# A change to a kernel

A Trainium2 kernel in raw Bass. Each change is traced through the code before it is run; then its result is given, and at the end why.

## The inputs

From the reference program:

~~~python
kernel_name = 'mk_decoder_preln_d1_seqx_r8_5a46d4'
~~~

The reference program's inputs, by name, type and shape:

~~~text
x: float32 [32, 128, 128]
ctx_1024: float32 [32, 128, 128]
L0_attn_W_attn: float32 [384, 128]
L0_attn_b_attn: float32 [384]
L0_attn_W_proj: float32 [128, 128]
L0_attn_b_proj: float32 [128]
L0_xattn_Wk: float32 [128, 128]
L0_xattn_Wv: float32 [128, 128]
L0_xattn_bv: float32 [128]
L0_xattn_Wq: float32 [128, 128]
L0_xattn_bq: float32 [128]
L0_xattn_Wo: float32 [128, 128]
L0_xattn_bo: float32 [128]
L0_ffn_router_w: float32 [8, 128]
L0_ffn_w_gate: float32 [8, 128, 256]
L0_ffn_w_up: float32 [8, 128, 256]
L0_ffn_w_down: float32 [8, 256, 128]
L0_ffn_sw_gate: float32 [128, 256]
L0_ffn_sw_up: float32 [128, 256]
L0_ffn_sw_down: float32 [256, 128]
L0_ffn_gate_w: float32 [1, 128]
~~~

## The kernel

This version passes the check below. Parts that the changes do not touch are left out, as marked.

~~~python
from contextlib import ExitStack
import concourse.bass as bass
from concourse import mybir
fp32 = mybir.dt.float32
fp32r = mybir.dt.float32r
bf16 = mybir.dt.bfloat16
u32 = mybir.dt.uint32
ALU = mybir.AluOpType
ACT = mybir.ActivationFunctionType
AX = mybir.AxisListType
B = 32
T = 128
C = 128
NH = 16
HD = C // NH
GB = 4
NG = B // GB
HJ = 4
NJ = NH // HJ
HR = 3 * HD
KR = HJ * HR
VW = 32
E = 8
FF = 256
NE = E + 1
# ... lines 26 to 32 left out
SPARE = E - 1
XROWS = E * REG + SPARE * T
TRASH = 2 * B * T
RW = 132
RK = 33
# ... lines 38 to 98 stand in the diff
FIRST_SLOT = -max(ahead for _, ahead, _, _ in ORDER)
END_SLOT = B - min(ahead for name, ahead, _, _ in ORDER if name not in LATE)
def timeline(s):
    out = []
    for name, ahead, part, which in ORDER:
        b = s + ahead
        if 0 <= b < LATE.get(name, B) and (which is None or b % GB == which):
            out.append((name, b // GB if name in GROUP_STAGES else b) + (() if part is None else (part,)))
    return out
SHARED = 4
# ... lines 109 to 119 stand in the diff
    for item in [x for s in range(FIRST_SLOT, END_SLOT) for x in timeline(s)]:
        name = item[0]
        if name not in BANK:
            continue
        bank = BANK[name][item[2]] if name == "project" else BANK[name]
        fill[item] = (bank, count[bank])
# ... lines 126 to 131 stand in the diff
    with ctx:
        def sb(name, shape, dt=fp32):
            return ctx.enter_context(nc.sbuf_tensor(name, shape, dt))
        def sem(name):
# ... lines 136 to 162 stand in the diff
        qa = sb("qa", [C, T])
        cm = sb("cm", [T, 2, C])
        xneg = sb("xneg", [T, 1])
# ... lines 166 to 169 left out
        xrow = sb("xrow", [T, 2, 2, GB, RW])
# ... lines 171 to 194 left out
        tab = sb("tab", [T, 4, E])
        tabrow = sb("tabrow", [1, 2, 128], u32)
        padpos = sb("padpos", [T, E], u32)
# ... lines 198 to 213 stand in the diff
        wM = sb("wM", [C, C])
        bqA = sb("bqA", [C, 1])
        bias1 = sb("bias1", [T, C])
        bias2 = sb("bias2", [T, C])
        wd = sb("wd", [128, NE, FT, C])
        flat = probs[:].rearrange("p r h t -> p (r h t)")
        raw = flat[:, 0:12 * C].rearrange("p (k c) -> p k c", c=C)
# ... lines 221 to 228 stand in the diff
        ids = sb("ids", [T, 1], u32)
        ramps = sb("ramps", [T, 32], u32)
        wgs_raw = flat[:, 3072:3072 + 2 * FF]
# ... lines 232 to 244 stand in the diff
        xh = vflat[:, 768:1536].rearrange("p (n f) -> p n f", n=3)
        xhT = flat[:, 3 * FT * 512:3 * FT * 512 + 768].rearrange("p (n f) -> p n f", n=3)
        ybuf = ctx_t
# ... lines 248 to 255 stand in the diff
        ctx_loaded = [sem(f"ctx_loaded{i}") for i in range(4)]
# ... lines 257 to 276 stand in the diff
        rows_copied = sem("rows_copied"); pool_const = sem("pool_const"); padded = sem("padded"); pad_in = sem("pad_in")
        tables = sem("tables"); table_ready = sem("table_ready"); pad_ready = sem("pad_ready")
        tabled = sem("tabled"); route_step = sem("route_step"); consts_cast = sem("consts_cast"); wgs_in = sem("wgs_in")
        wgs_split = sem("wgs_split"); wgu_hi_done = sem("wgu_hi_done"); wgu_split = sem("wgu_split")
        xb_split = sem("xb_split"); xb_hi_done = sem("xb_hi_done")
        gate_done = sem("gate_done"); up_done = sem("up_done"); silu_done = sem("silu_done"); h_ready = sem("h_ready")
        down_done = sem("down_done"); mixed = sem("mixed")
# ... lines 284 to 290 left out
        class Waits:
# ... lines 292 to 294 left out
            def ge(self, s, n):
                if n > self.passed.get(s, 0):
                    self.engine.wait_ge(s, n)
                    self.passed[s] = n
# ... lines 299 to 302 left out
            def bank_filled(self, item):
                bank, n = FILL[item]
                self.ge(filled[bank], n + 1)
                return PM[bank], drained[bank]
            def bank_read(self, item):
                if item[1] < 0:
# ... lines 309 to 314 stand in the diff
                        if name in stages:
                            stages[name](*args)
        def put_bank(item):
            return filled[FILL[item][0]]
        @block.sync
        def _(sp):
            w = Waits(sp)
            sp.dma_start(res[:, 0:GB, :], x[0:GB].rearrange("b t c -> t b c")).then_inc(x_in[0], 16)
            sp.dma_start(wa, W_attn.rearrange("(k p) c -> p k c", p=128)).then_inc(w_in, 16)
            sp.dma_start(cols[:, 0:1], b_attn[2 * C:3 * C].rearrange("(p a) -> p a", a=1)).then_inc(w_in, 16)
            sp.dma_start(cols[:, 1:2], bv.rearrange("(p a) -> p a", a=1)).then_inc(w_in, 16)
            sp.dma_start(cols[:, 2:3], bq.rearrange("(p a) -> p a", a=1)).then_inc(w_in, 16)
# ... lines 327 to 334 stand in the diff
            for e in range(NE):
                sp.dma_start(wd[:, e, :, :], (w_down[e] if e < E else sw_down).rearrange("(k p) c -> p k c", p=128))\
                    .then_inc(wd_in, 16)
            for k, m in enumerate((sw_gate, sw_up)):
                sp.dma_start(wgs_raw[:, k * FF:(k + 1) * FF], m).then_inc(wgs_in, 16)
            def turn_x2(b):
                if b + 4 >= B:
                    return
# ... lines 343 to 371 stand in the diff
                    sp.dma_start(wgu_raw[e // 4][:, e % 4, k * FF:(k + 1) * FF], m).then_inc(wgu_in[e // 4], 16)
            sp.wait_ge(pad_ready, 2)
            for j in range(SPARE):
                sp.dma_start(xs[E * REG + j * T:E * REG + (j + 1) * T, :], padrow[:, E + j, :]).then_inc(pad_in, 16)
            sp.wait_ge(pad_in, 16 * SPARE)
            sp.wait_ge(tables, 1)
            for e in range(E):
                row = sp.value_load(padpos[0:1, e:e + 1], min_val=0, max_val=XROWS - T)
# ... lines 380 to 402 left out
        def _(pool):
            w = Waits(pool)
            steps = [0]
            def step(ins):
                steps[0] += 1
                ins.then_inc(pool_step, 1)
                pool.wait_ge(pool_step, steps[0])
# ... lines 410 to 417 left out
            def const(ins):
                consts[0] += 1
                ins.then_inc(const_ready, 1)
                pool.wait_ge(const_ready, consts[0])
# ... lines 422 to 430 left out
            diagonal(ident16)
            const(pool.memset(causal[:], 0.0))
            const(pool.affine_select(out=causal[:], in_=causal[:], compare_op=ALU.is_ge, fill=MASKED, base=0,
# ... lines 434 to 444 stand in the diff
                                     pattern=[[1, 128]], channel_multiplier=-1))
            const(pool.memset(ones16[:], 1.0))
            const(pool.memset(xrow[:, :, :, :, C + 2:RW], 0.0))
# ... lines 448 to 453 left out
            pool.iota(ramps[:], pattern=[[128, 32]], base=0, channel_multiplier=0).then_inc(const_ready, 1)
            def norm_x(g):
                if g > 0:
                    norm_x_rows(g)
                part = res[:, g * GB:(g + 1) * GB, :]
                w.ge(x_normed, g + 1)
                if g == 0:
# ... lines 461 to 485 stand in the diff
                                   pattern=[[0, HJ], [1, T]], channel_multiplier=-1).then_inc(probs_ready, 1)
            def attn_out(b):
                w.bank_read(("attn_out", b))
                w.bank_read(("xout", b - 4))
# ... lines 490 to 500 stand in the diff
                pool.indirect_dma_start(out=ys, out_offset=bass.IndirectOffsetOnAxis(ap=xload_i[:, i % XL, C + 1:C + 2], axis=0),
                                        in_=ybuf[:, i % 4, :], in_offset=None).then_inc(y_written[i % 4], 16)
            for g in range(NG):
# ... lines 504 to 508 left out
        def _(pe):
            w = Waits(pe)
            pe.wait_ge(const_ready, FIRST_CONSTS)
            pe.wait_ge(w_in, 16 * W_LOADS)
            for k in range(3):
# ... lines 514 to 527 stand in the diff
            pe.matmul(PM[3][:, 2 * C:3 * C], bcol[:, 1, :], woT[:], start=True, stop=False)
            pe.matmul(PM[3][:, 2 * C:3 * C], one_row[:], rows[:, 1, :], start=False, stop=True).then_inc(filled[3], 1)
            def turn_x(g):
                bank = w.bank_free(("turn_x", g))
                w.ge(x_normed, g + 1)
                for u in range(GB):
# ... lines 534 to 577 stand in the diff
                w.bank_read(("project_v", b))
                for j in range(NJ):
                    for i in range(HJ):
                        h = j * HJ + i
                        mm = pe.matmul(bank[VW * i:VW * (i + 1), j * T:(j + 1) * T], vst[:, b % 4, h, :],
                                       probs[:, b % 2, h, :], start=True, stop=True, skip_group_check=True)
                mm.then_inc(put_bank(("values", b)), 1)
            def tall_sums(b):
                bank = w.bank_free(("tall_sums", b))
                w.bank_read(("values", b))
                for j in range(NJ):
                    mm = pe.transpose(bank[:, j * T:(j + 1) * T], yu[:, j * T:(j + 1) * T], ident[:])
                mm.then_inc(put_bank(("tall_sums", b)), 1)
            def turn_y(b):
# ... lines 592 to 640 left out
            def gate_up(g):
# ... lines 642 to 650 left out
                for f in range(FT):
                    w.ge(h_ready, FT * (g - 1) + f + 1)
                    for dst, col, done in ((PS[f], f * 128, gate_done), (PT[f], FF + f * 128, up_done)):
                        for r, (a, m) in enumerate(((wgs_hi, xT_hi), (wgs_hi, xT_lo), (wgs_lo, xT_hi))):
                            mm = pe.matmul(dst[:], a[:, col:col + 128], m[:, k, :], start=(r == 0), stop=(r == 2))
                        mm.then_inc(done, 1)
            def down(g):
# ... lines 658 to 665 left out
                for f in range(FT):
                    for t in range(GB):
                        mm = pe.matmul(PM[g % 2][:, t * C:(t + 1) * C], h_all[:, g % 2, f, t * T:(t + 1) * T],
# ... lines 669 to 675 stand in the diff
            for g in range(1, AHEAD):
                gate_up(g)
                down(g - 1)
            pe.wait_ge(tables, 2)
            for k in range(2):
                mm = pe.matmul(PM[2][0:1, k * 128:(k + 1) * 128], tab[:, 2 + k, 0:1], ident[:], start=True, stop=True)
# ... lines 682 to 739 left out
        def _(act):
# ... lines 741 to 746 left out
            def turn_max(b):
                bank, drain = w.bank_filled(("turn_max", b))
                w.ge(max_placed, 16 * b)
                act.activation(max_rows[:], bank[0:NH, 0:T], ACT.Copy).then_inc(drain, 1)
            def rstd_x(g):
                w.ge(x_stats, g + 1)
                if g == 0:
                    act.wait_ge(const_ready, FIRST_CONSTS)
                act.activation(ln1[:], mv1[:, :, 1], ACT.Ln, bias=eps[:, 0:1]).then_inc(x_ln, 1)
                w.ge(x_ln, g + 1)
# ... lines 757 to 778 stand in the diff
                w.bank_read(("tall_sums", b - 1))
                act.activation(yu[:], bank[:], ACT.Copy).then_inc(drain, 1)
            def turn_y(b):
                bank, drain = w.bank_filled(("turn_y", b))
                w.bank_read(("attn_out", b - 1))
                act.activation(ynT[:], bank[:, 0:T], ACT.Copy).then_inc(drain, 1)
            def rstd_xattn(b):
# ... lines 786 to 789 left out
            def turn_x2(b):
                bank, drain = w.bank_filled(("turn_x2", b))
# ... lines 792 to 815 left out
            def route(g):
                act.wait_ge(centred, g + 1)
                act.activation(mx9[:], mx9[:], ACT.Exp).then_inc(route_exped, 1)
            def split(g):
                w.ge(up_done, FT * (g - 1))
                act.activation(xT_hi[:, g % 2, :], x3T[:, g * GB * T:(g + 1) * GB * T], ACT.Copy).then_inc(xb_hi_done, 1)
            def silus(g):
                for f in range(FT):
                    act.wait_ge(gate_done, FT * g + f + 1)
                    w.ge(h_ready, FT * (g - 1) + f + 1)
                    act.activation(silu[:, f, :], PS[f][:], ACT.Silu).then_inc(silu_done, 1)
            def weights(n):
                for e in (2 * n, 2 * n + 1):
# ... lines 829 to 841 stand in the diff
                    split(g + 2)
            def round_x(i):
                act.wait_ge(xe_turned, i + 1)
                w.ge(xe_gated, i - 3)
                act.activation(xe_hi[:, i % 4, :], PT[i % 2][:, 0:T], ACT.Copy).then_inc(xe_hi_done, 1)
# ... lines 847 to 866 left out
        def _(dve):
            w = Waits(dve)
            steps = [0]
            def step(ins):
                steps[0] += 1
                ins.then_inc(dve_step, 1)
                dve.wait_ge(dve_step, steps[0])
            def group_stats(g):
# ... lines 875 to 878 left out
                for u in range(GB):
                    ins = dve.bn_stats(st1[:, u, :], res[:, g * GB + u, :])
                ins.then_inc(x_part, 1)
                w.ge(x_part, g + 1)
                w.ge(x_normed, g)
                for u in range(GB):
# ... lines 885 to 912 stand in the diff
            dve.tensor_copy(bias1[:], PM[3][:, C:2 * C])
            dve.tensor_copy(bias2[:], PM[3][:, 2 * C:3 * C]).then_inc(drained[3], 1)
            dve.wait_ge(drained[3], 1)
            dve.memset(rsum[:], 0.0).then_inc(setup_done, 1)
            def late_setup():
                dve.wait_ge(const_ready, CONSTS + STORES + ROUTE_CONSTS)
# ... lines 919 to 921 left out
                step(dve.tensor_copy(wgs_hi[:], wgs_raw))
                dve.tensor_tensor(wgs_lo[:], wgs_raw, wgs_hi[:].bitcast(fp32), ALU.subtract).then_inc(wgs_split, 1)
# ... lines 924 to 958 stand in the diff
                heads = bank[:].rearrange("p (h v) -> p h v", v=VW)
                dve.reciprocal(ysum[:].rearrange("p (h a) -> p h a", a=1), heads[:, :, HD:HD + 1]).then_inc(y_inverse, 1)
# ... lines 961 to 967 left out
            def attn_out(b):
                bank, drain = w.bank_filled(("attn_out", b))
# ... lines 970 to 972 left out
                dve.tensor_tensor(x1[:, b % 4, :], bank[:, 0:C], one(b), ALU.add).then_inc(drain, 1)
                w.bank_read(("attn_out", b))
                dve.bn_stats(st2[:], x1[:, b % 4, :]).then_inc(x1_part, 1)
# ... lines 976 to 981 stand in the diff
                dve.reduce_max(xneg[:], bank[:, 0:T], axis=AX.X, negate=True).then_inc(xneg_ready, 1)
            def turn_xprobs(b):
                w.bank_read(("xscores", b))
                dve.reciprocal(xinv[:], xsum[:, b % 2, :]).then_inc(x_inverse, 1)
            def xout(b):
                bank, drain = w.bank_filled(("xout", b))
# ... lines 988 to 1074 left out
            def split(g):
                dve.wait_ge(xb_hi_done, g + 1)
                w.ge(up_done, FT * (g - 1))
                dve.tensor_tensor(xT_lo[:, g % 2, :], x3T[:, g * GB * T:(g + 1) * GB * T], xT_hi[:, g % 2, :].bitcast(fp32), ALU.subtract)\
                    .then_inc(xb_split, 1)
# ... lines 1080 to 1085 left out
            def mix(g):
                dve.wait_ge(down_done, g + 1)
                for t in range(GB):
                    part = res[:, g * GB + t, :]
                    ins = dve.scalar_tensor_tensor(out=part, in0=PM[g % 2][:, t * C:(t + 1) * C], scalar=cwg[:, g * GB + t:g * GB + t + 1],
                                                   in1=part, op0=ALU.mult, op1=ALU.add)
                ins.then_inc(mixed, 1)
            def weights(n):
                for e in (2 * n, 2 * n + 1):
# ... lines 1095 to 1102 stand in the diff
            table()
            for g in range(1, AHEAD):
                if g + 1 <= AHEAD:
# ... lines 1106 to 1174 left out
~~~

## The check

Each version is built for the chip and then run in the instruction-level simulator with its race detector on. The run must end, and the outputs must be finite and agree with the reference within bounds. A version can fail by a data race, a semaphore race, a deadlock, NaN or inf, wrong values, a read of memory that it has not written, or a refusal by the build. The simulator fills memory that was never written with NaN and refuses most reads of bytes that still belong to an earlier tile.

## Change 1, to the kernel above

~~~diff
--- before.py
+++ after.py
@@ -38,61 +38,46 @@
 AHEAD = 3
 XL = 8
 ORDER = [
+    ("turn_ffn", -7, None, None),
+    ("scores", 0, None, None),
+    ("causal", 0, 0, None),
+    ("causal", 0, 1, None),
+    ("causal", 0, 2, None),
+    ("causal", 0, 3, None),
+    ("weights", -35, None, None),
     ("turn_x", 2, None, 0),
-    ("turn_ffn", -7, None, None),
-    ("stacks", 1, None, 0),
+    ("gate_up", -37, None, None),
+    ("turn_y", -3, None, None),
+    ("turn_x2", -4, None, None),
+    ("rstd_ffn", -6, None, None),
     ("rstd_x", 3, None, 0),
-    ("scores_t", -2, 2, None),
-    ("turn_max", -1, None, None),
-    ("scores_t", -2, 3, None),
     ("xscores", -5, None, None),
+    ("project", 2, 0, 0),
+    ("project", 2, 1, 0),
+    ("attn_out", -3, None, None),
+    ("norm_x_stats", 4, None, 0),
+    ("project_v", 1, None, None),
+    ("norm_ffn", -6, None, None),
+    ("norm_x", 3, None, 0),
+    ("route", -11, None, 0),
+    ("rstd_xattn", -3, None, None),
+    ("scores_t", -1, None, None),
+    ("exps", -1, 0, None),
+    ("exps", -1, 1, None),
+    ("exps", -1, 2, None),
+    ("exps", -1, 3, None),
+    ("split", -36, None, None),
+    ("turn_xprobs", -5, None, None),
+    ("norm_xattn", -3, None, None),
+    ("scatter", -13, 0, None),
+    ("scatter", -13, 1, None),
+    ("xproject", -4, None, None),
     ("router", -7, None, None),
-    ("stack_lo", 1, None, 3),
-    ("stack_lo", 1, None, 1),
-    ("stack_lo", 1, None, 2),
-    ("stack_lo", 1, None, 0),
-    ("scores", 0, 0, None),
-    ("project_v", 1, None, 2),
-    ("turn_y", -3, None, None),
-    ("project", 2, 5, 0),
-    ("turn_x2", -4, None, None),
-    ("stacks", 2, None, 3),
-    ("norm_x", 3, None, 0),
-    ("stacks", 2, None, 2),
-    ("project_v", 1, None, 0),
-    ("scores", 0, 1, None),
-    ("project_v", 1, None, 1),
-    ("stacks", 2, None, 1),
-    ("scatter", -12, 0, None),
-    ("rstd_ffn", -6, None, None),
-    ("attn_out", -3, None, None),
-    ("turn_xprobs", -5, None, None),
+    ("turn_max", 0, None, None),
+    ("xout", -5, None, None),
     ("values", -2, None, None),
-    ("project", 2, 1, 0),
-    ("project", 2, 3, 0),
-    ("project_v", 2, None, 3),
-    ("project", 2, 6, 0),
-    ("rstd_xattn", -3, None, None),
-    ("norm_ffn", -6, None, None),
-    ("norm_x_stats", 4, None, 0),
-    ("norm_xattn", -3, None, None),
-    ("scores", 0, 2, None),
-    ("scores", 0, 3, None),
-    ("project", 2, 0, 0),
-    ("xproject", -4, None, None),
-    ("scores_t", -1, 0, None),
-    ("project", 2, 4, 0),
-    ("project", 2, 2, 0),
-    ("project", 2, 7, 0),
-    ("xout", -5, None, None),
-    ("scores_t", -1, 1, None),
     ("tall_sums", -2, None, None),
-    ("scatter", -12, 1, None),
-    ("weights", -35, None, None),
-    ("split", -36, None, None),
-    ("gate_up", -37, None, None),
-    ("route", -11, None, 0),
-    ("ranks", -11, None, 0),
+    ("ranks", -12, None, 0),
 ]
 LATE = {"weights": NJ, "split": 2, "gate_up": 1}
 GROUP_STAGES = ("norm_x_stats", "rstd_x", "norm_x", "turn_x", "project", "route", "ranks")
@@ -109,11 +94,9 @@
 ROUTE_CONSTS = 4 + 2 * E + 4
 CONSTS = 8
 FIRST_CONSTS = 4
-STORES = 3
-W_LOADS = 16
-BANK = {"turn_xprobs": 1, "turn_x": 2, "turn_y": 1, "xproject": 2, "attn_out": 2, "values": 0,
-        "xscores": 2, "turn_ffn": 1, "xout": 3, "turn_max": 3, "project_v": 3, "tall_sums": 0,
-        "router": 1, "turn_x2": 0, "ranks": 0, "project": (0, 1, 1, 3, 3, 3, 2, 2)}
+STORES = 2
+W_LOADS = 15
+BANK = {"turn_xprobs": 3, "turn_x": 2, "turn_y": 1, "xproject": 2, "attn_out": 2, "values": 0, "xscores": 3, "turn_ffn": 1, "xout": 3, "turn_max": 3, "project_v": 1, "tall_sums": 0, "router": 1, "turn_x2": 0, "ranks": 2, "project": (1, 2)}
 SETUP_FILLS = (1, 1, 1, 1)
 def bank_fills():
     count, fill = list(SETUP_FILLS), {}
@@ -126,6 +109,14 @@
         count[bank] += 1
     return fill, count
 FILL, FILLS = bank_fills()
+def scores_before():
+    before, last = {}, None
+    for item in [x for s in range(FIRST_SLOT, END_SLOT) for x in timeline(s)]:
+        if item[0] in ("scores", "scores_t"):
+            before[item] = last
+            last = item
+    return before
+BEFORE = scores_before()
 def build(nc, x, ctx_in, W_attn, b_attn, W_proj, b_proj, Wk, Wv, bv, Wq, bq, Wo, bo, router_w,
           w_gate, w_up, w_down, sw_gate, sw_up, sw_down, gate_w, rope, lo_sign, out):
     ctx = ExitStack()
@@ -136,27 +127,29 @@
             return ctx.enter_context(nc.semaphore(name))
         res = sb("res", [T, B, C])
         x3T = sb("x3T", [C, B * T])
-        t_qk = sb("t_qk", [128, 2 * NJ, GB * T])
-        qk_stack = sb("qk_stack", [128, 4, 2 * NJ, T], fp32r)
+        xn1 = sb("xn1", [T, GB, C])
+        xT = sb("xT", [C, GB * T])
+        qk = sb("qk", [128, 2, 2, GB * T])
+        max_row = sb("max_row", [128, 2, HJ * T], fp32r)
+        one_row4 = sb("one_row4", [128, T], fp32r)
+        xe = sb("xe", [128, 2, 4, T], fp32r)
         wide = sb("wide", [128, 2 * E * 2 * FF], fp32r)
-        q_slots = wide[0:KR + 1, 0:4 * NJ * HJ * T].rearrange("p (r j i t) -> p r j i t", r=4, j=NJ, i=HJ)
+        k_heads = wide[:, 0:2 * HJ * GB * T].bitcast(fp32).rearrange("p (g i t) -> p g i t", g=2, i=HJ)
+        q_heads = wide[:, 2 * HJ * GB * T:].bitcast(fp32).rearrange("p (g i t) -> p g i t", g=2, i=HJ)
         wgu_hi = wide[:, 0:E * 2 * FF].rearrange("p (e f) -> p e f", e=E)
         wgu_lo = wide[:, E * 2 * FF:].rearrange("p (e f) -> p e f", e=E)
-        k_slots = sb("k_slots", [KR, 2, NJ, HJ, T], fp32r)
         negmax = sb("negmax", [T, 2, NH])
         max_rows = sb("max_rows", [NH, T], fp32r)
         probs = sb("probs", [T, 2, NH, T])
         vst = sb("vst", [T, GB, NH, VW])
-        xn1 = sb("xn1", [T, GB, C])
-        xT = sb("xT", [C, GB * T])
+        x1 = sb("x1", [T, 4, C])
+        x1b = sb("x1b", [T, 4, C])
+        yu = sb("yu", [T, NJ * T])
         xT_hi = sb("xT_hi", [C, 2, GB * T], fp32r)
         xT_lo = sb("xT_lo", [C, 2, GB * T], fp32r)
-        yu = sb("yu", [T, NJ * T])
         ysum = sb("ysum", [T, NH])
         yn = sb("yn", [T, C])
         ynT = sb("ynT", [C, T])
-        x1 = sb("x1", [T, 4, C])
-        x1b = sb("x1b", [T, 4, C])
         xn2 = sb("xn2", [T, C])
         ctx_t = sb("ctx_t", [T, 4, C])
         xcT = sb("xcT", [C, 2, 2, T])
@@ -198,16 +191,17 @@
         ident = sb("ident", [128, 128])
         ident16 = sb("ident16", [128, 128], bf16)
         causal = sb("causal", [T, HJ, T], bf16)
-        lo_rows = sb("lo_rows", [KR, 2])
         eps = sb("eps", [T, 1])
-        ropes = sb("ropes", [KR, 2, T])
-        bqk = sb("bqk", [KR, 2 * NJ])
+        ropes = sb("ropes", [128, 2, T])
+        bqk = sb("bqk", [128, 2])
         wr = sb("wr", [NE, C])
         cols = sb("cols", [C, 3])
         rows = sb("rows", [1, 4, C])
+        brow = sb("brow", [1, 2, C])
+        rope4 = sb("rope4", [HD // 2, 2, T])
+        rope_rows = sb("rope_rows", [HD // 2, 128])
         one_row = sb("one_row", [1, 128])
-        wqk_hi = sb("wqk_hi", [C, 2 * NJ, KR], fp32r)
-        wqk_lo = sb("wqk_lo", [C, 2 * NJ, KR], fp32r)
+        wqk = sb("wqk", [C, 2, C])
         wvT = sb("wvT", [C, C]); wpT = sb("wpT", [C, C]); woT = sb("woT", [C, C])
         wrT = sb("wrT", [C, NE])
         wA = sb("wA", [C, C])
@@ -221,8 +215,6 @@
         wa = raw[:, 0:3, :]
         wsq = raw[:, 3:8, :]
         bcol = raw[:, 8:10, :]
-        wqkT = raw[:, 10:12, :]
-        brow = flat[0:1, 12 * C:12 * C + 2 * NJ * KR].rearrange("p (k r) -> p k r", r=KR)
         h_all = flat[:, 0:2 * FT * 512].rearrange("p (r f t) -> p r f t", r=2, f=FT)
         silu = flat[:, 2 * FT * 512:3 * FT * 512].rearrange("p (f t) -> p f t", f=FT)
         kcol = sb("kcol", [T, 1])
@@ -232,13 +224,12 @@
         ramp32 = sb("ramp32", [T, 32])
         ypair = x3T[:].rearrange("p (b c) -> p b c", b=B)
         wgu_raw = [m[:, 0:4 * 2 * FF].rearrange("p (e f) -> p e f", e=4) for m in (vst[:].rearrange("p u h v -> p (u h v)"), flat)]
-        t_flat = t_qk[:].rearrange("p a t -> p (a t)")
-        xload = t_flat[:, 0:XL * RW].rearrange("p (n c) -> p n c", c=RW)
-        xload_i = xload.bitcast(u32)
-        padrow = t_flat[:, XL * RW:(XL + E + SPARE) * RW].rearrange("p (n c) -> p n c", c=RW)
-        padrow_i = padrow.bitcast(u32)
-        xe_hi = qk_stack[:, 0, 0:4, :]
-        xe_lo = qk_stack[:, 0, 4:8, :]
+        xload = sb("xload", [T, XL, RW])
+        xload_i = xload[:].bitcast(u32)
+        padrow = sb("padrow", [T, E + SPARE, RW])
+        padrow_i = padrow[:].bitcast(u32)
+        xe_hi = xe[:, 0]
+        xe_lo = xe[:, 1]
         yload = wide[:, 0:B * 2 * C].bitcast(fp32).rearrange("p (b r) -> p b r", b=B)
         vflat = vst[:].rearrange("p u h v -> p (u h v)")
         xsilu = vflat[:, 0:768].rearrange("p (n f) -> p n f", n=3)
@@ -248,8 +239,8 @@
         cmp32 = vflat[:, 1536:1536 + E * 32].rearrange("p (e k) -> p e k", e=E)
         xs = nc.dram_tensor("xs", (XROWS, RW), fp32).ap()
         ys = nc.dram_tensor("ys", (TRASH + (E + SPARE) * T, C), fp32).ap()
-        PS = [ctx.enter_context(nc.psum_tensor(f"ps_scores{i}", [T, 512], fp32)) for i in range(2)]
-        PT = [ctx.enter_context(nc.psum_tensor(f"ps_scores_t{i}", [T, 512], fp32)) for i in range(2)]
+        SC = [ctx.enter_context(nc.psum_tensor(f"ps_scores{i}", [T, 512], fp32)) for i in range(NJ)]
+        PS, PT = SC[0:2], SC[2:4]
         PM = [ctx.enter_context(nc.psum_tensor(f"ps_shared{i}", [T, 512], fp32)) for i in range(SHARED)]
         x_in = [sem("x_in0"), sem("x_in1")]
         w_in = sem("w_in"); wd_in = sem("wd_in"); wgu_in = [sem("wgu_in0"), sem("wgu_in1")]
@@ -257,20 +248,19 @@
         out_written = sem("out_written")
         filled = [sem(f"bank_filled{i}") for i in range(SHARED)]
         drained = [sem(f"bank_drained{i}") for i in range(SHARED)]
-        const_ready = sem("const_ready"); pool_step = sem("pool_step"); setup_done = sem("setup_done")
-        dve_step = sem("dve_step"); q_cleared = sem("q_cleared"); ones_set = sem("ones_set"); act_step = sem("act_step")
+        const_ready = sem("const_ready"); arranged = sem("arranged"); pool_step = sem("pool_step"); setup_done = sem("setup_done")
+        dve_step = sem("dve_step"); heads_cleared = sem("heads_cleared"); ones_set = sem("ones_set"); act_step = sem("act_step")
         x_stats = sem("x_stats"); x_rstd = sem("x_rstd"); x_centred = sem("x_centred"); x_normed = sem("x_normed")
-        x_part = sem("x_part"); x_ln = sem("x_ln"); xhi_done = sem("xhi_done"); xT_split = sem("xT_split")
+        x_part = sem("x_part"); x_ln = sem("x_ln");
         xbias_added = sem("xbias_added")
-        rounded = sem("rounded"); stacked = sem("stacked");
-        q_slotted = [sem(f"q_slotted{i}") for i in range(4)]; k_slotted = [sem(f"k_slotted{i}") for i in range(4)]
+        k_placed = [sem("k_placed0"), sem("k_placed1")]; q_placed = [sem("q_placed0"), sem("q_placed1")]
         scored = sem("scored"); maxed = sem("maxed"); scored_t = sem("scored_t")
         max_placed = sem("max_placed"); exped = sem("exped"); probs_ready = sem("probs_ready")
         y_inverse = sem("y_inverse")
         x1_part = sem("x1_part"); x1_stats = sem("x1_stats"); x1_ln = sem("x1_ln"); x1_rstd = sem("x1_rstd")
         x1b_ready = sem("x1b_ready"); xn2_ready = sem("xn2_ready"); xneg_ready = sem("xneg_ready")
         x_inverse = sem("x_inverse")
-        x2_part = sem("x2_part"); x2_stats = sem("x2_stats"); x2_ln = sem("x2_ln"); x2_rstd = sem("x2_rstd"); x2_centred = sem("x2_centred")
+        x2_part = sem("x2_part"); x2_stats = sem("x2_stats"); x2_ln = sem("x2_ln"); x2_rstd = sem("x2_rstd");
         xn3_ready = sem("xn3_ready");
         topped = sem("topped"); centred = sem("centred"); route_exped = sem("route_exped")
         ranked = sem("ranked"); routed = sem("routed"); scattered = [[sem(f"scattered{p}{u}") for u in range(GB)] for p in range(2)]
@@ -309,6 +299,10 @@
                     return
                 bank, n = FILL[item]
                 self.ge(drained[bank], n + 1)
+            def scores_free(self, item):
+                if BEFORE[item] is not None:
+                    name, b = BEFORE[item]
+                    self.ge(maxed if name == "scores" else exped, NJ * (b + 1))
             def run(self, stages):
                 for s in range(FIRST_SLOT, END_SLOT):
                     for name, *args in timeline(s):
@@ -327,8 +321,7 @@
             sp.dma_start(rows[:, 0, :], b_proj.rearrange("(a n) -> a n", a=1)).then_inc(w_in, 16)
             sp.dma_start(rows[:, 1, :], bo.rearrange("(a n) -> a n", a=1)).then_inc(w_in, 16)
             sp.dma_start(rows[:, 2:4, :], b_attn[0:2 * C].rearrange("(a k n) -> a k n", a=1, k=2)).then_inc(w_in, 16)
-            sp.dma_start(ropes[:], rope).then_inc(w_in, 16)
-            sp.dma_start(lo_rows[:], lo_sign).then_inc(w_in, 16)
+            sp.dma_start(rope4[:], rope[0:HD // 2]).then_inc(w_in, 16)
             sp.dma_start(res[:, GB:B, :], x[GB:B].rearrange("b t c -> t b c")).then_inc(x_in[1], 16)
             for u in range(4):
                 sp.dma_start(ctx_t[:, u, :], ctx_in[u]).then_inc(ctx_loaded[u], 16)
@@ -343,29 +336,20 @@
                 w.bank_read(("turn_x2", b))
                 sp.dma_start(ctx_t[:, b % 4, :], ctx_in[b + 4])\
                     .then_inc(ctx_loaded[b % 4], 16)
-            def stack_lo(b):
-                w.ge(stacked, b + 1)
-                if b < 4:
-                    sp.wait_ge(const_ready, CONSTS + STORES)
-                    sp.wait_ge(ones_set, 1)
-                w.ge(scored, NJ * (b - 1))
+            def project(g, n):
+                w.bank_read(("project", g, n))
+                if g < 2:
+                    sp.wait_ge(heads_cleared, 2 * g + n + 1)
+                w.ge(scored_t, NJ * GB * (g - 1))
+                heads, placed = ((k_heads, k_placed), (q_heads, q_placed))[n]
                 for i in range(HJ):
-                    r = slice(HR * i, HR * (i + 1))
-                    sp.dma_start(k_slots[r, b % 2, :, i, :].bitcast(fp32), qk_stack[r, b % 4, NJ:, :].bitcast(fp32)).then_inc(k_slotted[b % 4], 16)
-                w.ge(scored_t, NJ * (b - 3))
-                if b < 4:
-                    sp.wait_ge(q_cleared, b + 1)
-                for i in range(HJ):
-                    r = slice(HR * i, HR * (i + 1))
-                    sp.dma_start(q_slots[r, b % 4, :, i, :].bitcast(fp32), qk_stack[r, b % 4, 0:NJ, :].bitcast(fp32)).then_inc(q_slotted[b % 4], 16)
+                    sp.dma_start(heads[i:128:HJ, g % 2, i, :], qk[i:128:HJ, g % 2, 1 - n, :]).then_inc(placed[g % 2], 16)
             def turn_max(b):
                 w.bank_read(("turn_max", b))
-                if b < 4:
-                    sp.wait_ge(q_cleared, b + 1)
-                w.ge(scored_t, NJ * (b - 3))
-                sp.dma_start(q_slots[KR:KR + 1, b % 4].rearrange("p j i t -> p (j i) t").bitcast(fp32), max_rows[:].bitcast(fp32))\
-                    .then_inc(max_placed, 16)
-            w.run(dict(turn_x2=turn_x2, stack_lo=stack_lo, turn_max=turn_max))
+                w.ge(scored_t, NJ * (b - 1))
+                sp.dma_start(max_row[0:128:32, b % 2, :].rearrange("p (i t) -> p i t", i=HJ).bitcast(fp32),
+                             max_rows[:].bitcast(fp32)).then_inc(max_placed, 16)
+            w.run(dict(turn_x2=turn_x2, project=project, turn_max=turn_max))
             w.bank_read(("values", B - 1))
             for e in range(E):
                 for k, m in enumerate((w_gate[e], w_up[e])):
@@ -434,11 +418,10 @@
                                      pattern=[[0, HJ], [-1, T]], channel_multiplier=1))
             assert consts[0] == CONSTS
             norm_x_rows(0)
-            const(pool.memset(k_slots[:].bitcast(fp32), 0.0))
             const(pool.memset(vst[:], 0.0))
             const(pool.memset(vst[:, :, :, HD:HD + 1], 1.0))
             assert consts[0] == CONSTS + STORES
-            pool.memset(qk_stack[KR:KR + 1, :, NJ:, :].bitcast(fp32), 1.0).then_inc(ones_set, 1)
+            pool.memset(one_row4[:].bitcast(fp32), 1.0).then_inc(ones_set, 1)
             pool.wait_ge(ones_set, 1)
             const(pool.memset(tri16[:], 1.0))
             const(pool.affine_select(out=tri16[:], in_=tri16[:], compare_op=ALU.is_gt, fill=0.0, base=0,
@@ -461,25 +444,12 @@
                     pool.wait_ge(setup_done, 1)
                 pool.tensor_tensor(part, part, bias1[:].rearrange("p (a c) -> p a c", a=1).broadcast_to([T, GB, C]), ALU.add)\
                     .then_inc(xbias_added, 1)
-            def norm_xattn(b):
-                w.ge(x1_rstd, b + 1)
-                w.bank_read(("turn_x2", b - 1))
-                pool.tensor_scalar(xn2[:], x1[:, b % 4, :], mv2[:, 0:1], rs2[:, 0:1], ALU.subtract, ALU.mult)\
-                    .then_inc(xn2_ready, 1)
-            def norm_ffn(b):
-                g, u = b // GB, b % GB
-                row = xrow[:, g % 2, 0, u, 0:C]
-                w.ge(x2_rstd, b + 1)
-                w.ge(scattered[g % 2][u], 16 * 2 * (g // 2))
-                pool.tensor_tensor(row, res[:, b, :], mv3[:, 0:1].broadcast_to([T, C]), ALU.subtract).then_inc(x2_centred, 1)
-                w.ge(x2_centred, b + 1)
-                pool.tensor_tensor(row, row, rs3[:, 0:1].broadcast_to([T, C]), ALU.mult).then_inc(xn3_ready, 1)
             def scatter(b, k):
                 g, u = b // GB, b % GB
                 w.ge(routed, g + 1)
                 pool.indirect_dma_start(out=xs, out_offset=bass.IndirectOffsetOnAxis(ap=posu[:, g % 2, k, u:u + 1], axis=0),
                                         in_=xrow[:, g % 2, k, u, :], in_offset=None).then_inc(scattered[g % 2][u], 16)
-            def scores_t(b, j):
+            def exps(b, j):
                 w.ge(exped, NJ * b + j + 1)
                 part = probs[:, b % 2, j * HJ:(j + 1) * HJ, :]
                 pool.affine_select(out=part, in_=part, compare_op=ALU.is_ge, fill=0.0, base=0,
@@ -490,11 +460,10 @@
                 pool.tensor_tensor(x1b[:, b % 4, :], x1[:, b % 4, :], bias2[:], ALU.add).then_inc(x1b_ready, 1)
             def weights(n):
                 if n == 0:
-                    pool.wait_ge(stacked, B)
-                    pool.memset(padrow, 0.0).then_inc(pad_ready, 1)
+                    pool.memset(padrow[:], 0.0).then_inc(pad_ready, 1)
                     pool.wait_ge(pad_ready, 1)
                     pool.iota(padrow_i[:, :, C + 1], pattern=[[T, E + SPARE]], base=TRASH, channel_multiplier=1).then_inc(pad_ready, 1)
-            w.run({"norm_x": norm_x, "norm_xattn": norm_xattn, "norm_ffn": norm_ffn, "scores_t": scores_t,
+            w.run({"norm_x": norm_x, "exps": exps,
                    "attn_out": attn_out, "scatter": scatter, "weights": weights})
             for i in range(TILES):
                 pool.wait_ge(xe_y, i + 1)
@@ -514,14 +483,17 @@
                 pe.transpose(PM[0][:, k * C:(k + 1) * C], wa[:, k, :], ident[:])
             pe.transpose(PM[0][:, 3 * C:4 * C], wsq[:, 0, :], ident[:]).then_inc(filled[0], 1)
             pe.transpose(PM[1][:, 0:C], wsq[:, 4, :], ident[:])
-            pe.wait_ge(dve_step, 1)
-            for k in range(2 * NJ):
-                pe.matmul(PM[1][0:KR, 2 * C + k:2 * C + k + 1], brow[:, k, :], one_row[:, 0:1], start=True, stop=True)
-            pe.transpose(PM[1][:, C:C + NE], wr[:], ident[0:NE, 0:NE]).then_inc(filled[1], 1)
+            pe.transpose(PM[1][:, C:C + NE], wr[:], ident[0:NE, 0:NE])
+            pe.wait_ge(arranged, 2)
+            for k in range(2):
+                mm = pe.matmul(PM[1][:, 2 * C + k:2 * C + k + 1], brow[:, k, :], one_row[:, 0:1], start=True, stop=True)
+            mm.then_inc(filled[1], 1)
             pe.matmul(PM[2][:, 0:C], wsq[:, 3, :], wsq[:, 1, :], start=True, stop=True)
-            pe.matmul(PM[2][:, C:C + 1], wsq[:, 1, :], cols[:, 2:3], start=True, stop=True).then_inc(filled[2], 1)
+            pe.matmul(PM[2][:, C:C + 1], wsq[:, 1, :], cols[:, 2:3], start=True, stop=True)
+            pe.matmul(PM[2][:, 2 * C:4 * C], rope_rows[:], rope4[:].rearrange("p k t -> p (k t)"), start=True, stop=True).then_inc(filled[2], 1)
             pe.wait_ge(drained[0], 1)
             pe.wait_ge(drained[1], 1)
+            pe.wait_ge(dve_step, 1)
             pe.matmul(PM[3][:, 0:C], wsq[:, 2, :], woT[:], start=True, stop=True)
             pe.matmul(PM[3][:, C:2 * C], bcol[:, 0, :], wpT[:], start=True, stop=False)
             pe.matmul(PM[3][:, C:2 * C], one_row[:], rows[:, 0, :], start=False, stop=True)
@@ -534,44 +506,46 @@
                     mm = pe.transpose(bank[:, u * T:(u + 1) * T], xn1[:, u, :], ident[:])
                 mm.then_inc(put_bank(("turn_x", g)), 1)
             def project(g, n):
-                col = (n + NJ) % (2 * NJ)
                 bank = w.bank_free(("project", g, n))
-                w.ge(xT_split, g + 1)
+                w.bank_read(("turn_x", g))
                 if g == 0 and n == 0:
                     pe.wait_ge(setup_done, 1)
-                parts = ((wqk_hi, xT_hi), (wqk_hi, xT_lo), (wqk_lo, xT_hi))
-                for k, (a, m) in enumerate(parts):
-                    mm = pe.matmul(bank[0:KR, :], a[:, col, :], m[:, 0, :], start=(k == 0), stop=(k == 2))
-                mm.then_inc(put_bank(("project", g, n)), 1)
+                pe.matmul(bank[:], wqk[:, 1 - n, :], xT[:], start=True, stop=True).then_inc(put_bank(("project", g, n)), 1)
             def project_v(b):
                 bank = w.bank_free(("project_v", b))
-                w.ge(xT_split, b // GB + 1)
+                w.bank_read(("turn_x", b // GB))
                 if b < GB:
                     pe.wait_ge(setup_done, 1)
                 pe.matmul(bank[:, 0:C], xT[:, (b % GB) * T:(b % GB + 1) * T], wvT[:], start=True, stop=True)\
                     .then_inc(put_bank(("project_v", b)), 1)
-            def scores(b, j):
-                n = NJ * b + j
-                w.ge(maxed, n - 1)
-                if n == 0:
+            def scores(b):
+                g, ts = b // GB, slice(b % GB * T, (b % GB + 1) * T)
+                w.scores_free(("scores", b))
+                pe.wait_ge(k_placed[g % 2], 16 * HJ * (g // 2 + 1))
+                w.bank_read(("project", g, 1))
+                for j in range(NJ):
+                    r = slice(32 * j, 32 * (j + 1))
+                    pe.matmul(SC[j][:], qk[r, g % 2, 0, ts], k_heads[r, g % 2, :, ts], start=True, stop=False)
+            def causal_mask(b, j):
+                if b == 0 and j == 0:
                     pe.wait_ge(const_ready, CONSTS)
-                if j == 0:
-                    pe.wait_ge(k_slotted[b % 4], 16 * HJ * (b // 4 + 1))
-                pe.matmul(PS[j % 2][:], ident16[:], causal[:].rearrange("p a t -> p (a t)"), start=True, stop=False)
-                pe.matmul(PS[j % 2][:], qk_stack[0:KR, b % 4, j, :], k_slots[:, b % 2, j].rearrange("p a t -> p (a t)"), start=False, stop=True)\
-                    .then_inc(scored, 1)
+                pe.matmul(SC[j][:], ident16[:], causal[:].rearrange("p a t -> p (a t)"), start=False, stop=True).then_inc(scored, 1)
             def turn_max(b):
                 bank = w.bank_free(("turn_max", b))
                 w.ge(maxed, NJ * (b + 1))
                 pe.transpose(bank[0:NH, 0:T], negmax[:, b % 2, :], ident[:]).then_inc(put_bank(("turn_max", b)), 1)
-            def scores_t(b, j):
-                n = NJ * b + j
-                w.ge(exped, n - 1)
-                if j == 0:
-                    w.ge(max_placed, 16 * (b + 1))
-                    pe.wait_ge(q_slotted[b % 4], 16 * HJ * (b // 4 + 1))
-                pe.matmul(PT[j % 2][:], qk_stack[0:KR + 1, b % 4, NJ + j, :], q_slots[:, b % 4, j].rearrange("p a t -> p (a t)"),
-                          start=True, stop=True).then_inc(scored_t, 1)
+            def scores_t(b):
+                g, ts = b // GB, slice(b % GB * T, (b % GB + 1) * T)
+                w.scores_free(("scores_t", b))
+                w.ge(max_placed, 16 * (b + 1))
+                if b == 0:
+                    pe.wait_ge(ones_set, 1)
+                for j in range(NJ):
+                    pe.matmul(SC[j][:], one_row4[32 * j:32 * j + 1, :], max_row[32 * j:32 * j + 1, b % 2, :], start=True, stop=False)
+                pe.wait_ge(q_placed[g % 2], 16 * HJ * (g // 2 + 1))
+                for j in range(NJ):
+                    r = slice(32 * j, 32 * (j + 1))
+                    pe.matmul(SC[j][:], qk[r, g % 2, 1, ts], q_heads[r, g % 2, :, ts], start=False, stop=True).then_inc(scored_t, 1)
             def values(b):
                 bank = w.bank_free(("values", b))
                 w.ge(probs_ready, NJ * (b + 1))
@@ -669,7 +643,7 @@
                                        wd[:, E, f, :], start=(f == 0 and t == 0), stop=(f == FT - 1 and t == GB - 1),
                                        skip_group_check=True)
                 mm.then_inc(down_done, 1)
-            w.run(dict(turn_x=turn_x, project=project, project_v=project_v, scores=scores, turn_max=turn_max, scores_t=scores_t,
+            w.run(dict(turn_x=turn_x, project=project, project_v=project_v, scores=scores, causal=causal_mask, turn_max=turn_max, scores_t=scores_t,
                        values=values, tall_sums=tall_sums, turn_y=turn_y, attn_out=attn_out, turn_x2=turn_x2,
                        xproject=xproject, xscores=xscores, turn_xprobs=turn_xprobs, xout=xout, turn_ffn=turn_ffn,
                        router=router, ranks=ranks, gate_up=gate_up))
@@ -757,22 +731,18 @@
                 act.activation(rs1[:], ln1[:], ACT.Exp, scale=-0.5).then_inc(x_rstd, 1)
             def turn_x(g):
                 bank, drain = w.bank_filled(("turn_x", g))
-                act.activation(xT_hi[:, 0, :], bank[:], ACT.Copy).then_inc(xhi_done, 1)
+                for u in range(GB):
+                    w.bank_read(("project_v", GB * g - GB + u))
                 act.activation(xT[:], bank[:], ACT.Copy).then_inc(drain, 1)
-            def stacks(b):
-                u = b % GB
-                w.bank_read(("project", b // GB, 7))
-                w.ge(scored_t, NJ * (b - 3))
-                act.activation(qk_stack[0:KR, b % 4], t_qk[0:KR, :, u * T:(u + 1) * T], ACT.Copy).then_inc(rounded, 1)
             def project_v(b):
                 bank, drain = w.bank_filled(("project_v", b))
                 if b < GB:
                     act.wait_ge(const_ready, CONSTS + STORES)
                 act.activation(vst[:, b % 4, :, 0:HD], bank[:, 0:C].rearrange("p (h d) -> p h d", d=HD), ACT.Copy)\
                     .then_inc(drain, 1)
-            def scores_t(b, j):
+            def exps(b, j):
                 w.ge(scored_t, NJ * b + j + 1)
-                act.activation(probs[:, b % 2, j * HJ:(j + 1) * HJ, :].rearrange("p a t -> p (a t)"), PT[j % 2][:], ACT.Exp)\
+                act.activation(probs[:, b % 2, j * HJ:(j + 1) * HJ, :].rearrange("p a t -> p (a t)"), SC[j][:], ACT.Exp)\
                     .then_inc(exped, 1)
             def values(b):
                 bank, drain = w.bank_filled(("values", b))
@@ -829,13 +799,10 @@
                     act.wait_ge(wgu_in[e // 4], 16 * 2 * 4)
                     act.wait_ge(scored_t, NJ * B)
                     act.activation(wgu_hi[:, e, :], wgu_raw[e // 4][:, e % 4, :], ACT.Copy).then_inc(wgu_hi_done, 1)
-            def first_split(g):
-                w.bank_read(("project", NG - 1, 7))
-                split(g)
-            w.run(dict(turn_max=turn_max, rstd_x=rstd_x, turn_x=turn_x, stacks=stacks, project_v=project_v,
-                       scores_t=scores_t, values=values, turn_y=turn_y, rstd_xattn=rstd_xattn, turn_x2=turn_x2,
+            w.run(dict(turn_max=turn_max, rstd_x=rstd_x, turn_x=turn_x, project_v=project_v, exps=exps,
+                       values=values, turn_y=turn_y, rstd_xattn=rstd_xattn, turn_x2=turn_x2,
                        xproject=xproject, xscores=xscores, turn_xprobs=turn_xprobs, rstd_ffn=rstd_ffn, turn_ffn=turn_ffn,
-                       route=route, weights=weights, split=first_split))
+                       route=route, weights=weights, split=split))
             for g in range(AHEAD):
                 silus(g)
                 if g + 2 <= AHEAD:
@@ -885,28 +852,30 @@
                     ins = dve.bn_aggr(mv1[:, u, :], st1[:, u, :])
                 ins.then_inc(x_stats, 1)
             group_stats(0)
-            def clear(r):
-                dve.memset(q_slots[:, r].bitcast(fp32), 0.0).then_inc(q_cleared, 1)
+            def clear(m):
+                dve.memset(m, 0.0).then_inc(heads_cleared, 1)
             dve.wait_ge(w_in, 16 * W_LOADS)
-            dve.tensor_copy(brow.rearrange("p k (i a d) -> p (k i) a d", i=HJ, a=3),
-                            rows[:, 2:4, :].rearrange("p k (i a d) -> p (k i) a d", a=1, d=HD).broadcast_to([1, 2 * NH, 3, HD]))
             step(dve.tensor_copy(bcol, cols[:, 0:2].rearrange("p (k a) -> p k a", a=1).broadcast_to([C, 2, C])))
-            clear(0)
+            dve.tensor_copy(brow[:].rearrange("a k (r d i) -> a k r d i", r=NJ, i=HJ),
+                            rows[:, 2:4, :].rearrange("a k (r i d) -> a k r d i", r=NJ, i=HJ)).then_inc(arranged, 1)
+            dve.wait_ge(const_ready, FIRST_CONSTS)
+            dve.tensor_copy(rope_rows[:].rearrange("p (n d i) -> p n d i", n=2 * NJ, i=HJ),
+                            ident[0:HD // 2, 0:HD // 2].rearrange("p (n d i) -> p n d i", n=1, i=1)
+                            .broadcast_to([HD // 2, 2 * NJ, HD // 2, HJ])).then_inc(arranged, 1)
+            clear(k_heads[:, 0])
             dve.wait_ge(filled[1], 1)
-            dve.tensor_copy(bqk[:], PM[1][0:KR, 2 * C:2 * C + 2 * NJ])
             dve.tensor_copy(woT[:], PM[1][:, 0:C])
+            dve.tensor_copy(bqk[:], PM[1][:, 2 * C:2 * C + 2])
             dve.tensor_copy(wrT[:], PM[1][:, C:C + NE]).then_inc(drained[1], 1)
             dve.wait_ge(filled[0], 1)
-            dve.tensor_copy(wqkT.rearrange("p k c -> p (k c)"), PM[0][:, 0:2 * C])
+            for k in range(2):
+                dve.tensor_copy(wqk[:, k, :].rearrange("p (r d i) -> p r d i", r=NJ, i=HJ),
+                                PM[0][:, k * C:(k + 1) * C].rearrange("p (r i d) -> p r d i", r=NJ, i=HJ))
             dve.tensor_copy(wvT[:], PM[0][:, 2 * C:3 * C])
             dve.tensor_copy(wpT[:], PM[0][:, 3 * C:4 * C]).then_inc(drained[0], 1)
-            dve.wait_ge(drained[0], 1)
-            wqk = wqkT.rearrange("p k (i a d) -> p (k i) a d", a=1, d=HD).broadcast_to([C, 2 * NH, 3, HD])
-            hi, lo = (m[:].rearrange("p k (i a d) -> p (k i) a d", i=HJ, a=3) for m in (wqk_hi, wqk_lo))
-            step(dve.tensor_copy(hi, wqk))
-            dve.tensor_tensor(lo, wqk, hi.bitcast(fp32), ALU.subtract)
             dve.wait_ge(filled[2], 1)
             dve.tensor_scalar(wA[:], PM[2][:, 0:C], XSCALE, None, ALU.mult)
+            dve.tensor_copy(ropes[:].rearrange("p k t -> p (k t)"), PM[2][:, 2 * C:4 * C])
             dve.tensor_scalar(bqA[:], PM[2][:, C:C + 1], XSCALE, None, ALU.mult).then_inc(drained[2], 1)
             dve.wait_ge(filled[3], 1)
             dve.tensor_copy(wM[:], PM[3][:, 0:C])
@@ -924,35 +893,25 @@
             def norm_x_stats(g):
                 if g > 0:
                     group_stats(g)
-            def turn_x(g):
-                w.bank_read(("turn_x", g))
-                w.ge(xhi_done, g + 1)
-                dve.tensor_tensor(xT_lo[:, 0, :], xT[:], xT_hi[:, 0, :].bitcast(fp32), ALU.subtract).then_inc(xT_split, 1)
             def project(g, n):
                 bank, drain = w.bank_filled(("project", g, n))
-                col = (n + NJ) % (2 * NJ)
-                w.ge(stacked, g * GB)
-                dve.scalar_tensor_tensor(out=t_qk[0:KR, col, :].rearrange("p (u t) -> p u t", u=GB),
-                                         in0=bank[0:KR, :].rearrange("p (u t) -> p u t", u=GB), scalar=bqk[:, col:col + 1],
-                                         in1=ropes[:, col // NJ, :].rearrange("p (a t) -> p a t", a=1).broadcast_to([KR, GB, T]),
+                col = 1 - n
+                w.ge(scored_t, NJ * GB * (g - 1))
+                dve.scalar_tensor_tensor(out=qk[:, g % 2, col, :].rearrange("p (u t) -> p u t", u=GB),
+                                         in0=bank[:].rearrange("p (u t) -> p u t", u=GB), scalar=bqk[:, col:col + 1],
+                                         in1=ropes[:, col, :].rearrange("p (a t) -> p a t", a=1).broadcast_to([128, GB, T]),
                                          op0=ALU.add, op1=ALU.mult).then_inc(drain, 1)
-            def stack_lo(b):
-                u = b % GB
-                w.ge(rounded, b + 1)
-                for k, cs in enumerate((slice(0, NJ), slice(NJ, 2 * NJ))):
-                    part = qk_stack[0:KR, b % 4, cs, :]
-                    ins = dve.scalar_tensor_tensor(out=part, in0=part.bitcast(fp32), scalar=lo_rows[:, k:k + 1],
-                                                   in1=t_qk[0:KR, cs, u * T:(u + 1) * T], op0=ALU.mult, op1=ALU.add)
-                ins.then_inc(stacked, 1)
-                if b == 0:
-                    for r in range(1, 4):
-                        clear(r)
+            def turn_x(g):
+                if g == 0:
+                    clear(q_heads[:, 0])
+                    clear(k_heads[:, 1])
+                    clear(q_heads[:, 1])
                     late_setup()
-            def scores(b, j):
+            def row_max(b, j):
                 w.ge(scored, NJ * b + j + 1)
                 if j == 0:
                     w.bank_read(("turn_max", b - 2))
-                dve.reduce_max(negmax[:, b % 2, j * HJ:(j + 1) * HJ], PS[j % 2][:].rearrange("p (i t) -> p i t", i=HJ),
+                dve.reduce_max(negmax[:, b % 2, j * HJ:(j + 1) * HJ], SC[j][:].rearrange("p (i t) -> p i t", i=HJ),
                                axis=AX.X, negate=True).then_inc(maxed, 1)
             def tall_sums(b):
                 bank, drain = w.bank_filled(("tall_sums", b))
@@ -976,6 +935,17 @@
                 w.ge(x1_part, b + 1)
                 w.ge(xn2_ready, b)
                 dve.bn_aggr(mv2[:], st2[:]).then_inc(x1_stats, 1)
+            def norm_xattn(b):
+                w.ge(x1_rstd, b + 1)
+                w.bank_read(("turn_x2", b - 1))
+                dve.tensor_scalar(xn2[:], x1[:, b % 4, :], mv2[:, 0:1], rs2[:, 0:1], ALU.subtract, ALU.mult)\
+                    .then_inc(xn2_ready, 1)
+            def norm_ffn(b):
+                g, u = b // GB, b % GB
+                w.ge(x2_rstd, b + 1)
+                w.ge(scattered[g % 2][u], 16 * 2 * (g // 2))
+                dve.tensor_scalar(xrow[:, g % 2, 0, u, 0:C], res[:, b, :], mv3[:, 0:1], rs3[:, 0:1], ALU.subtract, ALU.mult)\
+                    .then_inc(xn3_ready, 1)
             def xscores(b):
                 bank, _ = w.bank_filled(("xscores", b))
                 w.bank_read(("xscores", b - 1))
@@ -1095,8 +1065,7 @@
                     dve.wait_ge(wgu_hi_done, e + 1)
                     dve.tensor_tensor(wgu_lo[:, e, :], wgu_raw[e // 4][:, e % 4, :], wgu_hi[:, e, :].bitcast(fp32), ALU.subtract)\
                         .then_inc(wgu_split, 1)
-            w.run(dict(norm_x_stats=norm_x_stats, turn_x=turn_x, project=project, stack_lo=stack_lo,
-                       scores=scores, tall_sums=tall_sums, attn_out=attn_out, xscores=xscores,
+            w.run(dict(norm_x_stats=norm_x_stats, turn_x=turn_x, project=project, causal=row_max, tall_sums=tall_sums, attn_out=attn_out, norm_xattn=norm_xattn, norm_ffn=norm_ffn, xscores=xscores,
                        turn_xprobs=turn_xprobs, xout=xout, router=router, route=route, ranks=ranks, weights=weights, split=split))
             dve.wait_ge(wgu_split, E)
             hidden(0)
~~~

### Trace

1. Hunks in order.
- ORDER: rewritten. `scores` and `scores_t` become one stage each, `causal` and `exps` are new with parts 0 to 3, `project` has two parts, `stacks` and `stack_lo` go, and `project_v` sits at ahead 1 after `project`.
- Constants: STORES 3 to 2, W_LOADS 16 to 15, BANK redrawn with `project` on (1, 2). `scores_before` builds BEFORE.
- SBUF: t_qk, qk_stack, k_slots, wqk_hi and wqk_lo go. qk, max_row, one_row4, xe, k_heads/q_heads (views of `wide`), brow, rope4, rope_rows, wqk, xload and padrow come.
- PSUM: SC[0..3], with PS and PT as its halves.
- Semaphores: arranged, heads_cleared, k_placed and q_placed come; the slotting and stacking ones go.
- Sync: rope4 load, `project` placement DMAs, new `turn_max`.
- Pool: one memset fewer, one_row4 memset, the norms moved away, `exps`.
- Tensor: setup transposes, `project`, `scores`, `causal_mask`, `scores_t`.
- Scalar: `turn_x` with new waits, `exps`, plain `split`.
- Vector: setup, `project`, `turn_x`, `row_max`, norms.

2. Counts. The lo_rows load is gone, so 15 loads remain for W_LOADS. The k_slots memset is gone, so two vst memsets match `assert consts[0] == CONSTS + STORES`. Per partition the removed buffers come to about 55 KB and the new ones to about 33 KB, so space falls.

3. Head layout. `wqk[:, k, :]` is written as (r d i) from (r i d), so head (j, i) lies in partitions 32j + 4d + i. The DMA `heads[i:128:HJ, g % 2, i, :]` copies residue i into slot i, and the rest of each slot is zero from `clear`. A matmul over rows 32j to 32j+31 thus contracts only head (j, i) in slot i. The negmax columns j*HJ+i reach partition 32j, slot i, of max_row, as `scores_t` reads them. The layout is consistent. Partition 16n + 4d + i gets rope row d, which assumes rows d and d+4 of the table are equal; the lines that make the table are not printed.

4. Setup. Does the tensor engine read brow or rope_rows before they are written? Both copies increment `arranged`, and `pe.wait_ge(arranged, 2)` stands in front of the bias and rope matmuls. bcol is covered by `pe.wait_ge(dve_step, 1)` before its matmul. The three groups in PM[2] each use start and stop together; nothing accumulates across them, so a cleared has_written bit costs nothing.

5. Clears. The order is k_heads 0, q_heads 0, k_heads 1, q_heads 1. The Sync wait `2 * g + n + 1` gives 1, 2, 3, 4 for (0,0), (0,1), (1,0), (1,1), which is that order. Reuse at g=2 waits scored_t at 16, that is batches 0 to 3, the last users of slot 0.

6. Placement semaphores. Each (g, n) issues four DMAs of 16, so 64 per group on parity g%2, and the wait is `16 * HJ * (g // 2 + 1)`. The DMAs of g+2 start only once all of g is scored, so a partial count from a later DMA cannot meet the wait. max_placed is also kept to one DMA at a time: `w.ge(max_placed, 16 * b)` precedes the rewrite of max_rows.

7. SC banks. BEFORE gives scores(1) after scores(0), scores_t(0) after scores(1), scores(2) after scores_t(0). The waits are maxed 4, maxed 8, exped 4. The four banks are therefore drained before each refill. The final scores_t(31) follows scores_t(30) and waits exped 124. Later gate_up uses of PS and PT follow values(31), which needs probs_ready 128.

8. Scalar `turn_x(g)` now holds `for u in range(GB): w.bank_read(("project_v", GB * g - GB + u))` before `act.activation(xT[:], bank[:], ACT.Copy)`. The purpose is to keep group g-1 of xT until all its value projections have read it. Who increments that drain? `project_v` on the same engine, with `.then_inc(drain, 1)` on the vst copy.

9. Slots. `("turn_x", 2, None, 0)` runs for g when s+2 = 4g, so s = 4g-2. `("project_v", 1, None, None)` runs for b = s+1, so b = 4g-1 falls in that same slot s = 4g-2. For u=3 the wait names exactly project_v(4g-1). In ORDER, `turn_x` comes right after `weights`, while `project_v` comes after `norm_x_stats`, well below. `run` walks `timeline(s)` in that order on every engine.

10. First trips. At g=0, s=-2, the items are -4 to -1, and `bank_read` passes over negative ones. At g=1, s=2, the items are 0, 1, 2, 3. project_v(0), (1), (2) were at s=-1, 0, 1. project_v(3) is due at s=2, later in the Scalar engine's own program.

11. Can another drain of bank 1 meet the count? Bank 1 holds project part 0, project_v, turn_y, turn_ffn and router. Its fills are setup (0), project(0,0) (1), project_v(0) (2), project_v(1) (3), project_v(2) (4). turn_y, turn_ffn and router have negative batches at s=2. Then in s=2 come project(1,0) (5) and project_v(3) (6). The wait is drained[1] ≥ 7, and five drains precede. The sixth, project(1,0), needs `w.bank_read(("turn_x", 1))` on the tensor engine, whose drain is the activation now held back. The seventh is the Scalar engine's own later copy. drained[1] stays at 5.

12. Can the Scalar engine get past? The Trainium skill's overview gives each engine its own instruction stream and program counter, so a wait in front of turn_x(1) holds the later project_v(3) copy. The tensor engine also stops: project(1,0) precedes project_v(3) there and waits for turn_x(1). This is a closed cycle that no timing opens.

13. Remaining places. Pool drops `wait_ge(stacked, B)`, but padrow now has its own bytes. `first_split` dropped a wait that guarded xT_hi when the projections used it; they no longer do. The Vector norm_ffn keeps its x2_rstd and scattered waits. The brow copy has four free dims before merging; k and r merge (128 = 4 × 32), leaving three. The new waits and operands examined here give no earlier failure.

14. Weighing. The self-wait at turn_x(1) is met on every schedule, in slot 2, before any output is written. The rope assumption and the unprinted lines would matter only after that. The forecast is a deadlock, with the Scalar engine stopped at drained[1] ≥ 7.

Verdict before the run: it deadlocks (chance of passing: 3 in 100).

### Result

The version deadlocked.

~~~text
DeadlockException: Deadlock detected!
simulate(): machine quiescent with 30 timeline(s) still parked — deadlock:
  core 0 I-10201: parked on SemWait { wait: SyncWait { sync_type: semaphore, id: 112, ant_name: Some("bank_filled1"), wait_mode: sem_ge_imm, wait_value: Some(6), wait_reg: None }, receive_overhead_ns: 7 }
  core 0 I-1646: parked on SemWait { wait: SyncWait { sync_type: semaphore, id: 142, ant_name: Some("exped"), wait_mode: sem_ge_imm, wait_value: Some(5), wait_reg: None }, receive_overhead_ns: 35 }
[cut]
~~~

## Trying a fix

Steps 9 to 12 found this fault. `bank_filled1` ≥ 6 is Vector's `project` (1, 0), and `exped` ≥ 5 is Pool's `exps` (1, 0); the other parked timelines are cut. The repair tried here puts `project_v` ahead of `turn_x`, keeping the wait that protects `xT`.

~~~diff
--- before.py
+++ after.py
@@ -46,4 +46,5 @@
     ("causal", 0, 3, None),
     ("weights", -35, None, None),
+    ("project_v", 1, None, None),
     ("turn_x", 2, None, 0),
     ("gate_up", -37, None, None),
@@ -57,5 +58,4 @@
     ("attn_out", -3, None, None),
     ("norm_x_stats", 4, None, 0),
-    ("project_v", 1, None, None),
     ("norm_ffn", -6, None, None),
     ("norm_x", 3, None, 0),
~~~

In slot 2, `project_v(3)` becomes fill 5 of bank 1, ahead of `project(1, 0)`, so Scalar waits for a drain of 6 that it has already issued. FILL renumbers all engines alike. `values(b - 4)` still precedes `project_v(b)` on the tensor engine, one slot earlier, so `vst` stays protected. What remains is a race or wrong value hidden behind slot 2, with the rope rows and the left-out lines the least certain. A pass is likelier than not. Chance of passing: 83 in 100.

The patched version passed the check.

The run confirms that slot 2 opens and that no later fault shows under this check; nothing was run on a chip. The patch cures the fault. It keeps the single `xT` and the new waits, and gives up `project_v` standing after `project`: `project(1, 0)` now needs the bank 1 drain of `project_v(3)` first. The printed lines show no second fault that needs mending, and no hunk of the change was tested alone.

## Why change 1 failed

A wait can end only if the increments it counts do not depend on anything behind it in its own engine's program. The rule comes from the code, and the Trainium skill gives each engine its own instruction stream.

Before the change, every fourth `project_v` had ahead 2, so project_v(4g-1) ran one slot before turn_x(g). The tensor engine's queue then put its read of `xT` ahead of the transposes whose fill `turn_x` awaits. A chip would hang too (not run).

The trace in hindsight. The forecast was right. Steps 8 to 12 decided it, and they hold. Step 3 left one doubt on unprinted lines, that the rope table's rows d and d+4 are equal; the patched version keeps those lines and passes, so they do no harm under this check. "Before any output is written" in step 14 rests on output lines that are left out. The trace named no second fault, and the passing run shows none.

To carry over. When a single buffer gains a wait for its old readers, find in each engine's program order where the awaited increment is issued and what it depends on; if the count cannot be reached without something that the waiting engine issues later, directly or through another engine, the wait cannot end.
